# A change to a kernel

A Trainium2 kernel in Tile for eight cores. Each change is traced through the code before it is run; then its result is given, and at the end why.

## The inputs

From the reference program:

~~~python
kernel_name = 'mk_xattn_ffn_d2_seqx_r4_96589d'
~~~

The reference program's inputs, by name, type and shape, before any split over the cores:

~~~text
x: bfloat16 [4, 1024, 256]
ctx_1024: bfloat16 [4, 77, 256]
L0_xattn_Wq: bfloat16 [256, 256]
L0_xattn_bq: bfloat16 [256]
L0_xattn_Wk: bfloat16 [256, 256]
L0_xattn_bk: bfloat16 [256]
L0_xattn_Wv: bfloat16 [256, 256]
L0_xattn_bv: bfloat16 [256]
L0_xattn_Wo: bfloat16 [256, 256]
L0_xattn_bo: bfloat16 [256]
L0_ffn_gate: bfloat16 [256, 8]
L0_ffn_W1: bfloat16 [8, 256, 512]
L0_ffn_b1: bfloat16 [8, 512]
L0_ffn_W2: bfloat16 [8, 512, 256]
L0_ffn_b2: bfloat16 [8, 256]
L1_xattn_Wq: bfloat16 [256, 1024]
L1_xattn_Wk: bfloat16 [256, 1024]
L1_xattn_Wv: bfloat16 [256, 1024]
L1_xattn_Wo: bfloat16 [1024, 256]
L1_xattn_bo: bfloat16 [256]
L1_xattn_q_gamma: bfloat16 [64]
L1_xattn_q_beta: bfloat16 [64]
L1_xattn_k_gamma: bfloat16 [64]
L1_xattn_k_beta: bfloat16 [64]
L1_ffn_gate_w: bfloat16 [8, 256]
L1_ffn_w1: bfloat16 [8, 256, 1024]
L1_ffn_b1: bfloat16 [8, 1024]
L1_ffn_w2: bfloat16 [8, 1024, 256]
L1_ffn_b2: bfloat16 [8, 256]
~~~

## The kernel

This version passes the check below. Parts that the changes do not touch are left out, as marked.

~~~python
import concourse.bass as bass
import concourse.tile as tile
from concourse import mybir, replica_groups
from concourse.libnrt import PhysicalAddress
from contextlib import ExitStack
ACT = mybir.ActivationFunctionType
ALU = mybir.AluOpType
AX = mybir.AxisListType
F32 = mybir.dt.float32
BF = mybir.dt.bfloat16
GROUP = [list(range(8))]
def input_shard_spec():
    return {
        "x": (("core_a", "core_b"), "hbm", None),
        "ctx_1024": (("core_a", "core_b"), None, None),
    }
class Task:
    def __init__(self, gen, prio, after=(), lat=0.0):
        self.gen, self.prio, self.after, self.lat = gen, prio, list(after), lat
        self.ready, self.done = 0.0, None
def run_tasks(tasks):
    now = 0.0
# ... lines 23 to 43 left out
def kernel(tc, ins, outs):
    nc = tc.nc
    out = outs[0]
    V, S, G, T = nc.vector, nc.scalar, nc.gpsimd, nc.tensor
    P = 128
    SC = 77
    with ExitStack() as es:
        cst = es.enter_context(tc.sbuf_pool(name="cst", bufs=1))
        wk = es.enter_context(tc.sbuf_pool(name="wk", bufs=2))
        xp = es.enter_context(tc.sbuf_pool(name="xp", bufs=4))
        hp = es.enter_context(tc.sbuf_pool(name="hp", bufs=3))
        p1 = es.enter_context(tc.psum_pool(name="p1", bufs=4))
        p2 = es.enter_context(tc.psum_pool(name="p2", bufs=2))
        S.preload_act_table_set("natural_log_exp_and_others")
        pid = nc.partition_id()
        def loadw(name, src, shape, eng=nc.sync):
            t = cst.tile(shape, BF, name=name)
            eng.dma_start(out=t[:], in_=src)
            return t
        kd = "(k p) n -> p k n"
        ident = cst.tile([P, P], BF, name="ident")
        G.memset(ident[:], 0.0)
        G.affine_select(out=ident[:], in_=ident[:], compare_op=ALU.not_equal, fill=1.0, base=0,
                        pattern=[[-1, P]], channel_multiplier=1)
        xr = cst.tile([P, 4, 256], BF, name="xr", tag="xr")
        xv = ins["x"][0].rearrange("(h p t) d -> h p t d", h=2, t=2)
        nc.sync.dma_start(out=xr[:, 0:2], in_=xv[0])
        ctx = cst.tile([SC, 256], BF, name="ctx")
        nc.scalar.dma_start(out=ctx[:], in_=ins["ctx_1024"][0])
        nc.sync.dma_start(out=xr[:, 2:4], in_=xv[1])
        w0 = cst.tile([P, 4, 2, 256], BF, name="w0", tag="W0")
        wk0 = w0[:, 0]
        nc.sync.dma_start(out=wk0, in_=ins["L0_xattn_Wk"].rearrange(kd, p=P))
        wq0 = w0[:, 1]
        nc.sync.dma_start(out=wq0, in_=ins["L0_xattn_Wq"].rearrange(kd, p=P))
        wv0 = w0[:, 2]
        nc.sync.dma_start(out=wv0, in_=ins["L0_xattn_Wv"].rearrange(kd, p=P))
        rowa = cst.tile([4, P], BF, name="rowa")
        r2 = "(a b) -> a b"
        nc.sync.dma_start(out=rowa[0:2, :], in_=ins["L0_xattn_bq"].rearrange(r2, b=P))
        nc.sync.dma_start(out=rowa[2:4, :], in_=ins["L0_xattn_bk"].rearrange(r2, b=P))
        brow = cst.tile([P, 3, 256], BF, name="brow")
        V.memset(brow[:], 0.0)
        for i, n in enumerate(["L0_xattn_bv", "L0_xattn_bo", "L1_xattn_bo"]):
            nc.sync.dma_start(out=brow[0:1, i, :], in_=ins[n].rearrange("(a b) -> a b", a=1))
        bv0, bo0, bo1 = brow[:, 0, :], brow[:, 1, :], brow[:, 2, :]
        wk1 = loadw("wk1", ins["L1_xattn_Wk"].rearrange(kd, p=P), [P, 2, 1024])
        rows = cst.tile([104, P], BF, name="rows")
        V.memset(rows[96:104, :], 0.0)
        for i, n in enumerate(["q_gamma", "q_beta", "k_gamma", "k_beta"]):
            nc.sync.dma_start(out=rows[96 + i:97 + i, :].rearrange("a (c d) -> a c d", c=2),
                              in_=ins["L1_xattn_" + n].rearrange("(a c d) -> a c d", a=1, c=1).broadcast_to((1, 2, 64)))
        nc.sync.dma_start(out=rows[0:32, :], in_=ins["L0_ffn_b1"].rearrange("e (a b) -> (e a) b", b=P))
        nc.sync.dma_start(out=rows[32:96, :], in_=ins["L1_ffn_b1"].rearrange("e (a b) -> (e a) b", b=P))
        b2p = cst.tile([P, 2, 256], BF, name="b2p")
        V.memset(b2p[:], 0.0)
        g1r = cst.tile([P, 256], BF, name="g1r")
        V.memset(g1r[:], 0.0)
        nc.sync.dma_start(out=g1r[0:8, :], in_=ins["L1_ffn_gate_w"][:, :])
        wv1 = loadw("wv1", ins["L1_xattn_Wv"].rearrange(kd, p=P), [P, 2, 1024])
        wo0 = w0[:, 3]
        nc.sync.dma_start(out=wo0, in_=ins["L0_xattn_Wo"].rearrange(kd, p=P))
        g0 = loadw("g0", ins["L0_ffn_gate"].rearrange(kd, p=P), [P, 2, 8])
        nc.sync.dma_start(out=b2p[0:8, 0, :], in_=ins["L0_ffn_b2"][:, :])
        nc.sync.dma_start(out=b2p[0:8, 1, :], in_=ins["L1_ffn_b2"][:, :])
        w10 = cst.tile([P, 8, 2, 512], BF, name="w10", tag="A")
        w20 = cst.tile([P, 8, 4, 256], BF, name="w20", tag="B")
        def load_ffn0(e):
            nc.sync.dma_start(out=w10[:, e:e + 2], in_=ins["L0_ffn_W1"][e:e + 2].rearrange("e (k p) n -> p e k n", p=P))
            nc.sync.dma_start(out=w20[:, e:e + 2], in_=ins["L0_ffn_W2"][e:e + 2].rearrange("e (k p) n -> p e k n", p=P))
        load_ffn0(0)
        w11 = cst.tile([P, 8, 2, 1024], BF, name="w11")
        w21 = cst.tile([P, 8, 8, 256], BF, name="w21")
        eps = cst.tile([P, 1], F32, name="eps")
        V.memset(eps[:], 1e-5)
        ones = cst.tile([P, P], BF, name="ones")
        V.memset(ones[:], 1.0)
        mk8 = cst.tile([P, 8], BF, name="mk8")
        V.memset(mk8[:], 1.0)
        G.affine_select(out=mk8[:], in_=mk8[:], compare_op=ALU.is_ge, fill=0.0, base=0,
                        pattern=[[-16, 8]], channel_multiplier=1)
        G.affine_select(out=mk8[:], in_=mk8[:], compare_op=ALU.is_ge, fill=0.0, base=15,
                        pattern=[[16, 8]], channel_multiplier=-1)
        def rstd(var_ap, np_, n, scale=1.0, name="rs"):
            v = wk.tile([P, 16], F32, name=name + "v", tag="rsv", bufs=3)
            r = wk.tile([P, 16], F32, name=name, tag="rs", bufs=3)
            S.activation(out=v[0:np_, 0:n], in_=var_ap, func=ACT.Ln, bias=eps[0:np_, 0:1], scale=scale)
            S.activation(out=r[0:np_, 0:n], in_=v[0:np_, 0:n], func=ACT.Exp, scale=-0.5)
            return r
        def ln_half(xh, xT, name, xn=None, pool=None):
            mv = wk.tile([P, 2, 2], F32, name="mv", tag="mv")
            for i in range(2):
                st = wk.tile([P, 6], F32, name="st", tag="st")
                V.bn_stats(out=st[:], in_=xh[:, i, :])
                V.bn_aggr(out=mv[:, i, :], in_=st[:])
            rs = rstd(mv[:, :, 1], P, 2)
            if xn is None:
                xn = wk.tile([P, 2, 256], BF, name="xn", tag="xn", bufs=1)
            for i in range(2):
                V.tensor_scalar(out=xn[:, i, :], in0=xh[:, i, :], scalar1=mv[:, i, 0:1],
                                scalar2=rs[:, i:i + 1], op0=ALU.subtract, op1=ALU.mult)
            yield 0.0, 3.0
            pt = pool("pt", [P, 2, 256], BF) if pool else p1.tile([P, 2, 256], BF, name="pt", tag="a")
            for k in range(2):
                for i in range(2):
                    T.transpose(pt[:, k, i * P:(i + 1) * P], xn[:, i, k * P:(k + 1) * P], ident[:])
            S.copy(out=xT[:], in_=pt[:])
            yield 0.25, 0.8
        def drain(g):
            for _ in g:
                pass
        wrm = wk.tile([P, 512], BF, name="wrm", tag="tT", bufs=2)
        V.memset(wrm[:], 0.0)
        def warm(n):
            pw = p2.tile([P, 512], F32, name="pw", tag="up")
            for _ in range(n):
                T.matmul(pw[:], lhsT=wrm[:, 0:P], rhs=wrm[:], start=True, stop=True)
        warm(5)
        blockA = ExitStack()
        stat = cst.tile([P, 2, 10], F32, name="stat")
        V.memset(stat[:], 1.0)
        peer = cst.tile([P, 2, 10], F32, name="peer")
        ccA = blockA.enter_context(tc.collective(replica_groups=GROUP, alternate_barrier_sems=True, shared_outs=[peer[:]], sems=1))
        xT0 = [wk.tile([P, 2, 256], BF, name=f"xT0{h}", tag="xT", bufs=4) for h in range(2)]
        lg = [ln_half(xr[:, 2 * h:2 * h + 2], xT0[h], "a0") for h in range(2)]
        next(lg[0])
        pc = p1.tile([P, 4], BF, name="pc", tag="a")
        T.transpose(pc[:], rowa[:], ident[0:4, 0:4])
        cols0 = cst.tile([P, 4], F32, name="cols0")
        pcx = p1.tile([P, 2, 80], BF, name="pcx", tag="a")
        for k in range(2):
            T.transpose(pcx[:, k, 0:SC], ctx[:, k * P:(k + 1) * P], ident[0:SC, 0:SC])
        cT = cst.tile([P, 2, SC], BF, name="cT")
        S.copy(out=cT[:], in_=pcx[:, :, 0:SC])
        S.copy(out=cols0[:], in_=pc[:])
        S.mul(out=cols0[:, 0:2], in_=cols0[:, 0:2], mul=0.25)
        next(lg[0])
        next(lg[1])
        cTr = cst.tile([P, 2, 17, SC], BF, name="cTr", tag="cTr")
        kbd = cst.tile([P, 2, 8, SC], BF, name="kbd", tag="kbd")
        for j in range(2):
            pk = p1.tile([P, SC], F32, name="pk", tag="a")
            for k in range(2):
                T.matmul(pk[:], lhsT=wk0[:, k, j * P:(j + 1) * P], rhs=cT[:, k, :], start=k == 0, stop=k == 1)
            kT = wk.tile([P, SC], BF, name="kT", tag="kT")
            S.activation(out=kT[:], in_=pk[:], func=ACT.Identity, bias=cols0[:, 2 + j:3 + j])
            V.tensor_tensor(out=kbd[:, j], in0=kT[:, None, :].broadcast_to((P, 8, SC)),
                            in1=mk8[:, :, None].broadcast_to((P, 8, SC)), op=ALU.mult)
        next(lg[1])
        for k in range(2):
            G.tensor_copy(out=cTr[:, k], in_=cT[:, k, None, :].broadcast_to((P, 17, SC)))
        M = cst.tile([P, 10, 16], F32, name="M")
        G.memset(M[:], 1.0)
        G.affine_select(out=M[:], in_=M[:], compare_op=ALU.is_ge, fill=0.0, base=0,
                        pattern=[[128, 10], [-77, 16]], channel_multiplier=1)
        G.affine_select(out=M[:], in_=M[:], compare_op=ALU.is_ge, fill=0.0, base=76,
                        pattern=[[-128, 10], [77, 16]], channel_multiplier=-1)
        qT = wk.tile([P, 2, 512], BF, name="qT0", tag="tT", bufs=2)
        for j in range(2):
            pq = p1.tile([P, 512], F32, name="pq", tag="a")
            for h in range(2):
                for k in range(2):
                    T.matmul(pq[:, h * 256:(h + 1) * 256], lhsT=wq0[:, k, j * P:(j + 1) * P], rhs=xT0[h][:, k, :],
                             start=k == 0, stop=k == 1)
            S.activation(out=qT[:, j, :], in_=pq[:], func=ACT.Identity, bias=cols0[:, j:j + 1], scale=0.25)
        NR = [128, 128, 128, 128, 104]
        E0a = cst.tile([P, 2, 5, 512], BF, name="E0", tag="Z")
        E0 = [E0a[:, j] for j in range(2)]
        for j in range(2):
            for t in range(5):
                n = NR[t]
                c = j * 5 + t
                ps = p1.tile([P, 512], F32, name="ps", tag="a")
                T.matmul(ps[0:n, :], lhsT=kbd[:, j].rearrange("p h s -> p (h s)")[:, t * P:t * P + n],
                         rhs=qT[:, j, :], start=True, stop=True)
                V.tensor_reduce(out=stat[0:n, 0, c:c + 1], in_=ps[0:n, :], axis=AX.X, op=ALU.max, negate=True)
                S.activation(out=E0[j][0:n, t, :], in_=ps[0:n, :], func=ACT.Exp, bias=stat[0:n, 0, c:c + 1],
                             accum_out=stat[0:n, 1, c:c + 1])
        me_of = {}
        for c in range(128):
            pa = PhysicalAddress.from_phys(c)
            me_of[pa.to_logical()] = pa
        for arm in tc.SwitchCoreId([mybir.EngineType.Pool], n=128):
            pr = replica_groups.get_hbm_peer(arm.pa)
            ccA.remote_dma(peer[:], stat[:], remote_sem=ccA.sems[0], pid=pr.peer_pid, routing_id=pr.peer_routing_id,
# ... lines 229 to 231 left out
        wq1 = cst.tile([P, 2, 1024], BF, name="wq1")
        wo1 = cst.tile([P, 8, 256], BF, name="wo1")
        late0 = {}
        kbd1 = cst.tile([P, 8, 2, SC], BF, name="kbd1", tag="kbd")
# ... lines 236 to 239 left out
        vbd1 = cst.tile([P, 10, 3, 65], BF, name="vbd1", tag="vbd")
        bk = cst.tile([P, 16, SC], BF, name="bk")
        brep = cst.tile([P, P], BF, name="brep")
        eye16 = cst.tile([P, 16], F32, name="eye16")
        G.memset(eye16[:], 0.0)
        G.affine_select(out=eye16[:], in_=eye16[:], compare_op=ALU.not_equal, fill=1.0, base=0,
                        pattern=[[-1, 16]], channel_multiplier=1)
        sdp = [cst.tile([P, P], BF, name=f"sdp{i}") for i in range(2)]
        for i in range(2):
            G.memset(sdp[i][:], 0.0)
        sel2 = cst.tile([P, 2], BF, name="sel2")
# ... lines 251 to 253 left out
        HB = [(0, 6), (6, 12), (12, 16)]
        cols = cst.tile([P, 104], F32, name="cols")
        g1 = cst.tile([P, 2, 8], BF, name="g1")
        pc = p1.tile([P, 104], BF, name="pc1", tag="a")
        T.transpose(pc[:], rows[:], ident[0:104, 0:104])
        S.copy(out=cols[:], in_=pc[:])
        S.mul(out=cols[:, 98:100], in_=cols[:, 98:100], mul=0.125)
        pg = p1.tile([P, 2, P], BF, name="pg", tag="a")
        for k in range(2):
            T.transpose(pg[:, k, :], g1r[:, k * P:(k + 1) * P], ident[:])
        V.tensor_copy(out=g1[:], in_=pg[:, :, 0:8])
        def ctx_side():
            kn = wk.tile([P, 16, 64], BF, name="kn", tag="an")
            kc = hp.tile([SC, 16, 64], BF, name="kc", tag="h")
            ksq = hp.tile([SC, 16, 64], BF, name="ksq", tag="h")
            km = cst.tile([SC, 16], F32, name="km")
            pk1 = [p2.tile([SC, 512], F32, name="pk1", tag=["dn", "ac"][n], bufs=1) for n in range(2)]
            for n in range(2):
                for k in range(2):
                    T.matmul(pk1[n][:], lhsT=cT[:, k, :], rhs=wk1[:, k, n * 512:(n + 1) * 512], start=k == 0, stop=k == 1)
            for n in range(2):
                hv = pk1[n][:].rearrange("p (h d) -> p h d", d=64)
                m_ = km[:, n * 8:n * 8 + 8]
                V.reduce_sum(out=m_, in_=hv, axis=AX.X)
                V.tensor_scalar(out=m_, in0=m_, scalar1=1.0 / 64, scalar2=None, op0=ALU.mult)
                V.tensor_tensor(out=kc[:, n * 8:n * 8 + 8], in0=hv, in1=m_[:, :, None].broadcast_to((SC, 8, 64)), op=ALU.subtract)
            S.activation(out=ksq[:], in_=kc[:], func=ACT.Square)
            ks = cst.tile([SC, 16], F32, name="ks")
            V.reduce_sum(out=ks[:], in_=ksq[:], axis=AX.X)
            krs = rstd(ks[:], SC, 16, scale=1.0 / 64, name="krs")
            G.tensor_tensor(out=kn[0:SC], in0=kc[:], in1=krs[0:SC, :, None].broadcast_to((SC, 16, 64)), op=ALU.mult)
            for i in range(10):
                n, nh = NT1[i], hi[i] - lo[i] + 1
                pv = p2.tile([P, 3, 64], F32, name="pv1", tag=["dn", "ac"][i % 2], bufs=1)
                for k in range(2):
                    T.matmul(pv[0:n, 0:nh, :], lhsT=cTr[:, k].rearrange("p h s -> p (h s)")[:, i * P:i * P + n],
                             rhs=wv1[:, k, lo[i] * 64:(hi[i] + 1) * 64], start=k == 0, stop=k == 1)
                G.tensor_copy(out=vbd1[:, i, 0:nh, 64], in_=M[:, i, lo[i]:hi[i] + 1])
                vt = wk.tile([P, 3, 64], BF, name="vt", tag="vt")
                S.copy(out=vt[0:n, 0:nh], in_=pv[0:n, 0:nh, :])
                G.tensor_tensor(out=vbd1[0:n, i, 0:nh, 0:64], in0=vt[0:n, 0:nh],
                                in1=M[0:n, i, lo[i]:hi[i] + 1, None].broadcast_to((n, nh, 64)), op=ALU.mult)
                yield 0.2, 0.1
            pkt = p1.tile([P, 8, SC + 1], BF, name="pkt", tag="a")
            for c in range(8):
                T.transpose(pkt[:, c, 0:SC], kn[0:SC].rearrange("p h d -> p (h d)")[:, c * P:(c + 1) * P], ident[0:SC, 0:SC])
            for hh in range(2):
                r = slice(hh * 64, hh * 64 + 64)
                S.activation(out=kbd1[r, :, hh, :], in_=pkt[r, :, 0:SC], func=ACT.Identity,
                             bias=cols[r, 99:100], scale=cols[r, 98:99])
            yield 0.5, 1.0
            V.tensor_copy(out=brep[:], in_=cols[:, 97:98].broadcast_to((P, P)))
            for (h0, h1) in HB:
                pb_ = p1.tile([P, 6, SC], F32, name="pbk", tag="a")
                for c in range(h0 // 2, h1 // 2):
                    T.matmul(pb_[:, c * 2 - h0:c * 2 - h0 + 2, :], lhsT=brep[:], rhs=kbd1[:, c], start=True, stop=True)
                V.tensor_tensor(out=bk[:, h0:h1], in0=pb_[:, 0:h1 - h0, :], in1=eye16[:, h0:h1, None].broadcast_to((P, h1 - h0, SC)), op=ALU.mult)
            yield 0.6, 0.0
        def centre_wq():
            for k in range(2):
                wm = wk.tile([P, 16], F32, name="wm", tag="wm")
                V.tensor_copy(out=wm[:, 0:1], in_=x2[0][:, 0, 0:1])
                wv = wq1[:, k, :].rearrange("p (h d) -> p h d", h=16)
                V.reduce_sum(out=wm[:], in_=wv, axis=AX.X)
                V.tensor_scalar(out=wm[:], in0=wm[:], scalar1=1.0 / 64, scalar2=None, op0=ALU.mult)
                G.tensor_tensor(out=wv, in0=wv, in1=wm[:, :, None].broadcast_to((P, 16, 64)), op=ALU.subtract)
                yield 0.0, 1.5
        gb = [cst.tile([P, 2, P], BF, name=f"gb{h}") for h in range(2)]
        for h in range(2):
            G.memset(gb[h][:], 0.0)
        def softmax_gate(xT, g):
            pl = p1.tile([P, 2, 8], F32, name="pl", tag="a")
            for i in range(2):
                for k in range(2):
                    T.matmul(pl[:, i, :], lhsT=xT[:, k, i * P:(i + 1) * P], rhs=g[:, k, :], start=k == 0, stop=k == 1)
            m8 = wk.tile([P, 2, 8], F32, name="m8", tag="m8")
            for i in range(2):
                V.max(out=m8[:, i, :], in_=pl[:, i, :])
            pr_ = wk.tile([P, 2, 8], F32, name="prb", tag="prb")
            V.tensor_tensor(out=pr_[:], in0=pl[:], in1=m8[:, :, 0:1].broadcast_to((P, 2, 8)), op=ALU.subtract)
            S.activation(out=pr_[:], in_=pr_[:], func=ACT.Exp)
            return pl, m8, pr_
        def gates0(xT, h, Gt):
            pl, m8, pr_ = softmax_gate(xT, g0)
            mk = wk.tile([P, 2, 8], F32, name="mk0", tag="mk0")
            V.tensor_tensor(out=mk[:], in0=pl[:], in1=m8[:, :, 1:2].broadcast_to((P, 2, 8)), op=ALU.is_ge)
            sm = wk.tile([P, 2], F32, name="sm", tag="sm")
            V.reduce_sum(out=sm[:], in_=pr_[:], axis=AX.X)
            V.reciprocal(out=sm[:], in_=sm[:])
            V.tensor_tensor(out=pr_[:], in0=pr_[:], in1=sm[:, :, None].broadcast_to((P, 2, 8)), op=ALU.mult)
            V.tensor_tensor(out=Gt[:], in0=mk[:], in1=pr_[:], op=ALU.mult)
            V.reduce_sum(out=sm[:], in_=Gt[:], axis=AX.X)
            V.tensor_scalar(out=sm[:], in0=sm[:], scalar1=1e-12, scalar2=None, op0=ALU.max)
            V.reciprocal(out=sm[:], in_=sm[:])
            V.tensor_tensor(out=Gt[:], in0=Gt[:], in1=sm[:, :, None].broadcast_to((P, 2, 8)), op=ALU.mult)
            V.tensor_copy(out=gb[h][:, :, 0:8], in_=Gt[:])
        gTs = [cst.tile([P, 2, P], BF, name=f"gT{h}") for h in range(2)]
        def expert_cols(h, late_=False):
            pgt = p2.tile([P, 2, P], BF, name="pgt", tag="dn", bufs=1) if late_ else p1.tile([P, 2, P], BF, name="pgt", tag="a")
            for i in range(2):
                T.transpose(pgt[:, i, :], gb[h][:, i, :], ident[:])
            S.copy(out=gTs[h][:], in_=pgt[:])
        def prelude0(h):
            x1 = late0["x1"]
            yield from ln_half(x1[h], xT1[h], "f")
            gates0(xT1[h], h, G0[h])
            yield 0.2, 2.5
            expert_cols(h)
            yield 0.15, 0.5
            pb = p1.tile([P, 2, 256], F32, name="pb", tag="a")
            for i in range(2):
                T.matmul(pb[:, i, :], lhsT=gTs[h][:, i, :], rhs=b2p[:, 0, :], start=True, stop=True)
            V.tensor_tensor(out=x2[h][:], in0=pb[:], in1=x1[h][:], op=ALU.add)
            yield 0.25, 0.3
        def ffn(xTs, h_, w1, w2, cb, nh, Gt, accs):
# ... lines 369 to 371 left out
            for e in range(9):
                ht = hp.tile([P, nh, 256], BF, name="h", tag="h") if e < 8 else None
                for i2 in range(4 if e == 8 else max(4, nh // 2)):
                    if e < 8 and i2 < nh // 2:
                        ph = p2.tile([P, 2, 256], F32, name="ph", tag="up")
# ... lines 377 to 380 left out
                        for u in range(2):
                            i = i2 * 2 + u
                            S.activation(out=ht[:, i, :], in_=ph[:, u, :], func=ACT.Relu, bias=cols[:, cb + e * nh + i:cb + e * nh + i + 1])
                        yield 0.46, 0.0
                    if prev is not None:
                        pe_, ph_ = prev
                        i, part = i2 // 2, i2 % 2
                        if i2 == 0:
                            py = p2.tile([P, 2, 256], F32, name="py", tag="dn" if e % 2 else "ac", bufs=1)
                        for k in range(part * nh // 2, (part + 1) * nh // 2):
                            T.matmul(py[:, i, :], lhsT=ph_[:, k, i * P:(i + 1) * P], rhs=w2[:, pe_, k, :], start=k == 0, stop=k == nh - 1)
                        if part == 1:
                            V.scalar_tensor_tensor(out=acc[:, i, :], in0=py[:, i, :], scalar=Gt[:, i, pe_:pe_ + 1], in1=acc[:, i, :],
                                                   op0=ALU.mult, op1=ALU.add)
                        yield 0.11 * nh / 2, 0.0
                prev = (e, ht)
        qTh, qrs = {}, {}
        def attn1_q(h):
            yield from ln_half(x2[h], xT2[h], "a1")
            qT1 = wk.tile([P, 8, 256], BF, name="qT1", tag="qT1", bufs=1)
            pss = p1.tile([P, 2, 16], F32, name="pss", tag="a")
            for c2 in range(4):
                pq = p1.tile([P, 2, 256], F32, name="pq1", tag="a")
# ... lines 404 to 407 left out
                sq = wk.tile([P, 2, 256], BF, name="sq", tag="sq", bufs=2)
                S.activation(out=sq[:], in_=pq[:], func=ACT.Square)
                V.tensor_scalar(out=qT1[:, c2 * 2:c2 * 2 + 2, :], in0=pq[:], scalar1=cols[:, 96:97], scalar2=None, op0=ALU.mult)
                yield 0.5, 0.0
                for u in range(2):
                    c = c2 * 2 + u
                    for i in range(2):
                        T.matmul(pss[:, i, c * 2:c * 2 + 2], lhsT=sq[:, u, i * P:(i + 1) * P], rhs=sel2[:], start=True, stop=True)
                yield 0.2, 0.0
            v = wk.tile([P, 2, 16], F32, name="qvar", tag="qvar")
            S.activation(out=v[:], in_=pss[:], func=ACT.Ln, bias=eps[:], scale=1.0 / 64)
            rs = wk.tile([P, 2, 16], F32, name="rsq", tag="rsq")
            S.activation(out=rs[:], in_=v[:], func=ACT.Exp, scale=-0.5)
            for i in range(2):
                S.activation(out=sdp[i][:, 0:16], in_=v[:, i], func=ACT.Exp, scale=0.5)
            qTh[h], qrs[h] = qT1, rs
            yield 0.0, 0.3
        def attn1(h_, i, lat):
            xh, qTt, rs = x2[h_], qTh[h_], qrs[h_][:, i]
            psd = p1.tile([P, P], BF, name="psd", tag="a")
            T.transpose(psd[:], sdp[i][:], ident[:])
            sdT = wk.tile([P, P], BF, name="sdT", tag="sdT")
            S.copy(out=sdT[:], in_=psd[:])
            yield 0.1, 0.4
            E = wk.tile([P, 16, SC], BF, name="E", tag="E")
            mx = wk.tile([P, 16], F32, name="mxh", tag="mxh")
            for (h0, h1) in HB:
                nh = h1 - h0
                psc = p1.tile([P, 6, SC], F32, name="psc", tag="a")
# ... lines 437 to 440 left out
                sc = wk.tile([P, 6, SC], F32, name="sc", tag="sc", bufs=3)
                V.tensor_tensor(out=sc[:, 0:nh], in0=psc[:, 0:nh, :], in1=rs[:, h0:h1, None].broadcast_to((P, nh, SC)), op=ALU.mult)
                V.reduce_max(out=mx[:, h0:h1], in_=sc[:, 0:nh], axis=AX.X)
                E_ = G if h0 == 0 else V
# ... lines 445 to 448 left out
            ET = wk.tile([P, 10, P], BF, name="ET", tag="ET")
            Ef = E[:].rearrange("p h s -> p (h s)")
            for (a, b) in ((0, 5), (5, 10)):
                pet = p1.tile([P, 5, P], BF, name="pet", tag="a")
# ... lines 453 to 462 left out
            an = wk.tile([P, 16, 64], BF, name="an", tag="an")
            rc = wk.tile([P, 16], F32, name="rc", tag="rc")
# ... lines 465 to 467 left out
            for h in range(16):
                if h == HB[bi][0]:
                    pav = p1.tile([P, 6, 65], F32, name="pav", tag="a")
# ... lines 471 to 483 left out
            pat = p1.tile([P, 8, P], BF, name="pat", tag="a")
            for c in range(8):
                T.transpose(pat[:, c, :], an[:].rearrange("p h d -> p (h d)")[:, c * P:(c + 1) * P], ident[:])
            aT = wk.tile([P, 8, P], BF, name="aT", tag="tT", bufs=2)
            S.copy(out=aT[:], in_=pat[:])
            yield 0.5, 1.3 * lat
            po = p1.tile([P, 256], F32, name="po1", tag="a")
# ... lines 491 to 496 left out
            def __init__(self, make):
                self.make = make
            def __missing__(self, k):
                self[k] = self.make(k)
                return self[k]
        def half_T(n):
            return Lazy(lambda h: wk.tile([P, 2, 256], BF, name=f"{n}{h}", tag="xT", bufs=4))
        def half_x(n):
            return Lazy(lambda h: xp.tile([P, 2, 256], F32, name=f"{n}{h}", tag="xs"))
        xT1, xT2, xT3 = half_T("xT1"), half_T("xT2"), half_T("xT3")
        x2, x3 = half_x("x2"), half_x("x3")
        G0 = [cst.tile([P, 2, 8], F32, name=f"G0{h}") for h in range(2)]
        P0 = [Task(prelude0(h), 1 + 0.1 * h) for h in range(2)]
        C = Task(ctx_side(), 3, P0)
# ... lines 511 to 518 left out
        NB = 9
        W = NB * P
        F16 = mybir.dt.float16
        I32 = mybir.dt.int32
        idf = cst.tile([P, P], F16, name="idf")
        i8 = cst.tile([P, 8], F32, name="i8")
        c8 = cst.tile([P, 2, 8], F32, name="c8")
        pcol = cst.tile([P, NB], F32, name="pcol")
        xn3 = [cst.tile([P, 2, 256], BF, name="xn30"), None]
        mk1_ = cst.tile([P, 4, 8], F32, name="mk1_")
        rk = cst.tile([P, 4, 8], F32, name="rk")
        cn = cst.tile([P, 2, 2, 8], F32, name="cn")
        wtok = cst.tile([P, 4], F32, name="wtok")
        kp = cst.tile([P, 4], F32, name="kp")
        tri = cst.tile([P, P], BF, name="tri")
        onef = cst.tile([P, P], F16, name="onef")
        lt = cst.tile([P, 8], F32, name="lt")
        zz = cst.tile([P, P], BF, name="zz")
        bo = cst.tile([P, 2, 8], F32, name="bo")
        late = {}
        def consts1():
# ... lines 540 to 550 left out
            ltm = cst.tile([P, 15], F32, name="ltm")
# ... lines 552 to 555 left out
        def open_late():
            ixp = cst.tile([P, W + 512], F16, name="ixp", tag="cTr")
            late["ixp"] = ixp
            G.iota(ixp[:, 0:W], pattern=[[1, W]], base=0, channel_multiplier=0, allow_small_or_imprecise_dtypes=True)
            cev = cst.tile([P, 8, 8], F16, name="cev")
            G.memset(cev[:], 0.0)
            a = cst.tile([P, 8, 4, 256], BF, name="allf", tag="B")
            rt = cst.tile([P, 2 * 2 * W + NB * 256], BF, name="rt", tag="A")
            late["PG"] = [rt[:, h * 2 * W:(h + 1) * 2 * W].rearrange("p (t s) -> p t s", t=2) for h in range(2)]
            late["y"] = rt[:, 4 * W:].rearrange("p (b d) -> p b d", b=NB)
            late["xs"] = cst.tile([P, 2, 2, W], BF, name="xs", tag="Z")
# ... lines 567 to 570 left out
        def prelude1(h):
            if h:
                xn3[1] = cst.tile([P, 2, 256], BF, name="xn31", tag="xr")
            other = (lambda n, shape, dt: p2.tile(shape, dt, name=n, tag="dn" if n == "pt" else "ac", bufs=1)) if h == 0 else None
            yield from ln_half(x3[h], xT3[h], "f", xn3[h], other)
            r = slice(2 * h, 2 * h + 2)
            pl = other("pl", [P, 2, 8], F32) if h == 0 else p1.tile([P, 2, 8], F32, name="pl", tag="a")
# ... lines 578 to 580 left out
            m8 = wk.tile([P, 2, 8], F32, name="m8", tag="m8")
            ix = wk.tile([P, 2, 8], mybir.dt.uint32, name="ix", tag="ix")
# ... lines 583 to 585 left out
            ixf = wk.tile([P, 2], F32, name="ixf", tag="ixf")
# ... lines 587 to 589 left out
            cb = wk.tile([P, 8], BF, name="cb", tag="cb")
            V.tensor_tensor(out=cb[:], in0=mk1_[:, 2 * h], in1=mk1_[:, 2 * h + 1], op=ALU.add)
            pr_ = wk.tile([P, 2, 8], F32, name="prb", tag="prb")
# ... lines 593 to 596 left out
            pcn = p1.tile([P, 2, 8], F32, name="pcn", tag="a")
# ... lines 598 to 602 left out
            ge = wk.tile([P, 2, 8], F32, name="ge", tag="ge")
# ... lines 604 to 608 left out
            pos = wk.tile([P, 2], F32, name="pos", tag="pos")
            V.reduce_sum(out=pos[:], in_=ge[:], axis=AX.X)
            PG = late["PG"][h]
            for i in range(2):
                V.tensor_scalar(out=PG[:, i, :], in0=late["ixp"][:, 0:W], scalar1=pos[:, i:i + 1], scalar2=None, op0=ALU.is_equal)
            posh = wk.tile([P, 2], F16, name="posh", tag="posh")
            V.tensor_copy(out=posh[:], in_=pos[:])
            V.tensor_copy(out=cn[:, h, 1], in_=pcn[:, 1])
            ov = wk.tile([P, 8], F32, name="ov", tag="ov")
            V.scalar_tensor_tensor(out=ov[:], in0=cn[:, h, 1], scalar=128.0, in1=i8[:], op0=ALU.is_gt, op1=ALU.mult)
            ei = wk.tile([P, 1], I32, name="ei", tag="ei")
# ... lines 620 to 622 left out
        def load_over(h):
            ev = nc.values_load(late["ei", h][0:1, 0:1], engines=[mybir.EngineType.SP, mybir.EngineType.Pool], min_val=0, max_val=7)
            s1 = cst.tile([P, 2, 1024], BF, name=f"s1{h}", tag=["wk1", "wq1"][h])
            s2 = cst.tile([P, 8, 256], BF, name=f"s2{h}", tag=["wv1", "wo1"][h])
            nc.sync.dma_start(out=s1[:], in_=ins["L1_ffn_w1"][bass.ds(ev, 1)].rearrange("e (k p) n -> p (e k) n", p=P))
            nc.sync.dma_start(out=s2[:], in_=ins["L1_ffn_w2"][bass.ds(ev, 1)].rearrange("e (k p) n -> p (e k) n", p=P))
            G.tensor_copy(out=bo[:, h, :], in_=cols[:, 32:96].rearrange("p (e i) -> p e i", e=8)[:, bass.ds(ev, 1), :].rearrange("p e i -> p (e i)"))
            late["s", h] = (s1, s2)
        def side1(h):
# ... lines 632 to 636 left out
            V.tensor_copy(out=gb[h][:, :, 0:8], in_=mk1_[:, 2 * h:2 * h + 2])
            expert_cols(h, True)
            ppos = p2.tile([P, 256], F32, name="ppos", tag="dn", bufs=1)
            for i in range(2):
                T.matmul(ppos[:, i * P:(i + 1) * P], lhsT=late["posh", h][:, i:i + 1].broadcast_to((P, P)), rhs=idf[:], start=True, stop=True)
            S.copy(out=late["ixp"][:, W + h * 256:W + (h + 1) * 256], in_=ppos[:])
            yield 0.4, 0.5
        def sparse_ffn(h):
            PG, y, xs = late["PG"][h], late["y"], late["xs"][:, h]
            for q in range(3):
                c = slice(q * 384, q * 384 + 384)
                for k in range(2):
                    pg_ = p2.tile([P, 384], F32, name="pgx", tag="up")
                    for i in range(2):
                        T.matmul(pg_[:], lhsT=xn3[h][:, i, k * P:(k + 1) * P], rhs=PG[:, i, c], start=i == 0, stop=i == 1)
                    if k == 0:
                        S.copy(out=xs[:, k, c], in_=pg_[:])
                    else:
                        V.tensor_copy(out=xs[:, k, c], in_=pg_[:])
                yield 0.8, 0.3 if q else 0.0
            acc = p2.tile([P, 2, 256], F32, name="acc", tag="ac", bufs=1)
            T.matmul(acc[:].rearrange("p a b -> p (a b)"), lhsT=zz[:], rhs=b2p[:].rearrange("p a b -> p (a b)"), start=True, stop=False)
            for i in range(2):
                T.matmul(acc[:, i, :], lhsT=gTs[h][:, i, :], rhs=b2p[:, 1, :], start=False, stop=False)
            posB = late["ixp"][:, W + h * 256:W + (h + 1) * 256]
            def back(blk, last):
                PT = wk.tile([P, 256], BF, name="PT", tag="PT", bufs=2)
                V.tensor_scalar(out=PT[:], in0=posB, scalar1=pcol[:, blk:blk + 1], scalar2=None, op0=ALU.is_equal)
                for i in range(2):
                    T.matmul(acc[:, i, :], lhsT=PT[:, i * P:(i + 1) * P], rhs=y[:, blk, :], start=False, stop=last and i == 1)
            def down(blk, ht):
                w2 = w21[:, blk] if blk < 8 else late["s", h][1]
                py = p2.tile([P, 256], F32, name="pyb", tag="dn", bufs=1)
                for k in range(8):
                    T.matmul(py[:], lhsT=ht[:, k, :], rhs=w2[:, k, :], start=k == 0, stop=k == 7)
                V.tensor_copy(out=y[:, blk, :], in_=py[:])
            prev, prev2 = None, None
            for blk in [0, 1, 2, 3, 4, 5, 8, 6, 7]:
                w1 = w11[:, blk] if blk < 8 else late["s", h][0]
                ht = hp.tile([P, 8, P], BF, name="hs", tag="h")
                for q in range(2):
                    ph = p2.tile([P, 4, P], F32, name="phs", tag="up")
# ... lines 679 to 682 left out
                    for u in range(4):
                        i = q * 4 + u
                        bcol = cols[:, 32 + blk * 8 + i:33 + blk * 8 + i] if blk < 8 else bo[:, h, i:i + 1]
                        if h == 0 or u % 2 == 0:
                            S.activation(out=ht[:, i, :], in_=ph[:, u, :], func=ACT.Relu, bias=bcol)
                        else:
                            V.tensor_scalar(out=ht[:, i, :], in0=ph[:, u, :], scalar1=bcol, scalar2=0.0, op0=ALU.add, op1=ALU.max)
                    yield 0.55, 0.0
# ... lines 691 to 693 left out
                if prev2 is not None:
                    back(prev2, False)
                    yield 0.27, 0.0
                prev2 = prev[0] if prev is not None else None
                prev = (blk, ht)
            down(*prev)
            back(prev2, False)
            back(prev[0], True)
            if h == 0:
                x4 = xp.tile([P, 2, 256], F32, name="x4", tag="xs")
                for i in range(2):
                    S.activation(out=x4[:, i, :], in_=acc[:, i, :], func=ACT.Copy, scale=wtok[:, i:i + 1])
                late["x4"] = x4
            else:
                late["acc"] = acc
            yield 1.7, 0.5
        def count():
            cc, cev = late["cc"], late["cev"]
            cnt = cst.tile([P, 8], F16, name="cnt")
# ... lines 713 to 717 left out
            for t in (2, 3):
                V.tensor_tensor(out=rk[:, t], in0=rk[:, t], in1=cn[:, 0, 1], op=ALU.add)
            V.tensor_tensor(out=cev[:], in0=cev[:], in1=lt[:, :, None].broadcast_to((P, 8, 8)), op=ALU.mult)
            pcv = p1.tile([P, 8, 8], F32, name="pcv", tag="a")
            T.matmul(pcv[:], lhsT=onef[:], rhs=cev[:], start=True, stop=True)
            offs = cst.tile([P, 8], F32, name="offs")
            V.reduce_sum(out=offs[:], in_=pcv[:].rearrange("p r e -> p e r"), axis=AX.X)
            kk = cst.tile([P, 4, 8], F32, name="kk")
            V.tensor_tensor(out=kk[:], in0=rk[:], in1=offs[:, None, :].broadcast_to((P, 4, 8)), op=ALU.add)
            V.tensor_scalar(out=kk[:], in0=kk[:], scalar1=640.0, scalar2=None, op0=ALU.is_lt)
            V.tensor_tensor(out=kk[:], in0=kk[:], in1=mk1_[:], op=ALU.mult)
            V.reduce_sum(out=kp[:], in_=kk[:], axis=AX.X)
            V.tensor_tensor(out=wtok[:, 2:4], in0=wtok[:, 2:4], in1=kp[:, 2:4], op=ALU.mult)
            yield 0.0, 0.1
        def combine(t):
            a = late["allf"]
            h, i = t // 2, t % 2
            src, sc_ = (late["x4"], kp[:, t:t + 1]) if h == 0 else (late["acc"], wtok[:, t:t + 1])
            V.scalar_tensor_tensor(out=a[:, 0, t, :], in0=src[:, i, :], scalar=sc_, in1=x3[h][:, i, :], op0=ALU.mult, op1=ALU.add)
        def send(t):
            a, cc = late["allf"], late["cc"]
            h, i = t // 2, t % 2
            for arm in tc.SwitchCoreId([mybir.EngineType.Pool, mybir.EngineType.SP], n=128):
# ... lines 741 to 743 left out
                if me:
                    m = replica_groups.get_dma_mask_from_physical(arm.pa.phys, root.phys)
                    cc.remote_dma(a[:, me, t, :], a[:, 0, t, :], remote_sem=cc.sems[1 + t],
                                  pid=root.pnc, routing_id=root.rid, dma_engine_mask=m)
                else:
                    tot = sum(replica_groups.get_dma_mask_from_physical(me_of[base + r].phys, arm.pa.phys).bit_count() for r in range(1, 8))
                    cc.wait_inc(cc.sems[1 + t], tot, acquire=[a[:, :, t, :]])
                    nc.sync.dma_start(out=out[:, :, :].rearrange("b (c h p t) d -> h t p (b c) d", c=2, h=2, t=2)[h][i],
                                      in_=a[:, :, t, :])
        def overload(h):
            load_over(h)
            yield 0.0, 0.0
        def blk(name):
            return tc.block(name=name, schedule_with_timeline_sim=True)
        def front(g):
            for v in g:
                if v[0] == "cut":
                    return
                yield v
# ... lines 763 to 765 left out
        with blk("b1"):
            with tc.manual_schedule(engines={mybir.EngineType.SP}):
                V.tensor_copy(out=w10[0:1, 2, 0, 0:1], in_=peer[0:1, 0, 0:1])
                load_ffn0(2)
                load_ffn0(4)
                load_ffn0(6)
                nc.sync.dma_start(out=wq1[:], in_=ins["L1_xattn_Wq"].rearrange(kd, p=P))
                nc.sync.dma_start(out=wo1[:], in_=ins["L1_xattn_Wo"].rearrange(kd, p=P))
                for e in range(8):
                    nc.sync.dma_start(out=w11[:, e], in_=ins["L1_ffn_w1"][e].rearrange("(k p) n -> p k n", p=P))
                    nc.sync.dma_start(out=w21[:, e], in_=ins["L1_ffn_w2"][e].rearrange("(k p) n -> p k n", p=P))
            warm(8)
            vbd = cst.tile([P, 2, 5, P], BF, name="vbd", tag="vbd")
            G.memset(vbd[:, :, 4, :], 0.0)
            for t in range(5):
                n = NR[t]
                pv = p1.tile([P, 256], F32, name="pv", tag="a")
                for k in range(2):
                    T.matmul(pv[0:n, :], lhsT=cTr[:, k].rearrange("p h s -> p (h s)")[:, t * P:t * P + n],
                             rhs=wv0[:, k, :], start=k == 0, stop=False)
                T.matmul(pv[0:n, :], lhsT=ones[:, 0:n], rhs=bv0, start=False, stop=True)
                V.tensor_tensor(out=vbd[0:n, :, t, :].rearrange("p j (h d) -> p j h d", h=8),
                                in0=pv[0:n, :].rearrange("p (j h d) -> p j h d", j=2, h=8),
                                in1=M[0:n, t, None, 0:8, None].broadcast_to((n, 2, 8, 16)), op=ALU.mult)
            gm = cst.tile([P, 10], F32, name="gm")
            V.tensor_tensor(out=gm[:], in0=stat[:, 0], in1=peer[:, 0], op=ALU.min)
            dd = cst.tile([P, 2, 10], F32, name="dd")
            V.tensor_tensor(out=dd[:, 0], in0=gm[:], in1=stat[:, 0], op=ALU.subtract)
            V.tensor_tensor(out=dd[:, 1], in0=gm[:], in1=peer[:, 0], op=ALU.subtract)
            S.activation(out=dd[:], in_=dd[:], func=ACT.Exp)
            den = cst.tile([P, 2, 10], F32, name="den")
            V.tensor_tensor(out=den[:, 0], in0=dd[:, 0], in1=stat[:, 1], op=ALU.mult)
            V.tensor_tensor(out=den[:, 1], in0=dd[:, 1], in1=peer[:, 1], op=ALU.mult)
            V.tensor_tensor(out=den[:, 0], in0=den[:, 0], in1=den[:, 1], op=ALU.add)
            V.reciprocal(out=den[:, 0], in_=den[:, 0])
            V.tensor_tensor(out=dd[:, 0], in0=dd[:, 0], in1=den[:, 0], op=ALU.mult)
            for j in range(2):
                V.tensor_tensor(out=vbd[:, j], in0=vbd[:, j], in1=dd[:, 0, j * 5:j * 5 + 5, None].broadcast_to((P, 5, P)), op=ALU.mult)
            aT0 = wk.tile([P, 2, 512], BF, name="aT0", tag="tT", bufs=2)
            for j in range(2):
                pa_ = p1.tile([P, 512], F32, name="pa", tag="a")
                for t in range(5):
                    n = NR[t]
                    T.matmul(pa_[:], lhsT=vbd[0:n, j, t, :], rhs=E0[j][0:n, t, :], start=t == 0, stop=t == 4)
                if j == 0:
                    S.copy(out=aT0[:, j, :], in_=pa_[:])
                else:
                    V.tensor_copy(out=aT0[:, j, :], in_=pa_[:])
            x1 = [xp.tile([P, 2, 256], F32, name=f"x1{h}", tag="xs") for h in range(2)]
            late0["x1"] = x1
            for h in range(2):
                po = p1.tile([P, 2, 256], F32, name="po", tag="a")
                for i in range(2):
                    t = h * 2 + i
                    for k in range(2):
                        T.matmul(po[:, i, :], lhsT=aT0[:, k, t * P:(t + 1) * P], rhs=wo0[:, k, :], start=k == 0, stop=False)
                    T.matmul(po[:, i, :], lhsT=ones[:], rhs=bo0, start=False, stop=True)
                V.tensor_tensor(out=x1[h][:], in0=po[:], in1=xr[:, 2 * h:2 * h + 2], op=ALU.add)
            run_tasks(P0)
# ... lines 825 to 833 left out
        LO = Task(overload(0), 1.4, [P1r])
        SI = [Task(side1(0), 6, [P1r]), Task(side1(1), 6, [P1])]
        FF = Task(sparse_ffn(0), 12, [P1r, SI[0], LO])
# ... lines 837 to 864 left out
~~~

## The check

Each version is built for the chip and then run in the instruction-level simulator with its race detector on. The run must end, and the outputs must be finite and agree with the reference within bounds. A version can fail by a data race, a semaphore race, a deadlock, NaN or inf, wrong values, a read of memory that it has not written, or a refusal by the build. The simulator fills memory that was never written with NaN and refuses most reads of bytes that still belong to an earlier tile. Tile gives a tile its slot at its first write; tiles of one tag take their slots in the order in which the code first writes them, while other ready work may be reordered; a deadlock over slots is found when the kernel is built.

## Change 1, to the kernel above

~~~diff
--- before.py
+++ after.py
@@ -207,6 +207,18 @@
                              start=k == 0, stop=k == 1)
             S.activation(out=qT[:, j, :], in_=pq[:], func=ACT.Identity, bias=cols0[:, j:j + 1], scale=0.25)
         NR = [128, 128, 128, 128, 104]
+        vbd = cst.tile([P, 2, 5, P], BF, name="vbd")
+        G.memset(vbd[:, :, 4, :], 0.0)
+        def values0(t):
+            n = NR[t]
+            pv = p2.tile([P, 256], F32, name="pv", tag="up")
+            for k in range(2):
+                T.matmul(pv[0:n, :], lhsT=cTr[:, k].rearrange("p h s -> p (h s)")[:, t * P:t * P + n],
+                         rhs=wv0[:, k, :], start=k == 0, stop=False)
+            T.matmul(pv[0:n, :], lhsT=ones[:, 0:n], rhs=bv0, start=False, stop=True)
+            V.tensor_tensor(out=vbd[0:n, :, t, :].rearrange("p j (h d) -> p j h d", h=8),
+                            in0=pv[0:n, :].rearrange("p (j h d) -> p j h d", j=2, h=8),
+                            in1=M[0:n, t, None, 0:8, None].broadcast_to((n, 2, 8, 16)), op=ALU.mult)
         E0a = cst.tile([P, 2, 5, 512], BF, name="E0", tag="Z")
         E0 = [E0a[:, j] for j in range(2)]
         for j in range(2):
@@ -219,6 +231,8 @@
                 V.tensor_reduce(out=stat[0:n, 0, c:c + 1], in_=ps[0:n, :], axis=AX.X, op=ALU.max, negate=True)
                 S.activation(out=E0[j][0:n, t, :], in_=ps[0:n, :], func=ACT.Exp, bias=stat[0:n, 0, c:c + 1],
                              accum_out=stat[0:n, 1, c:c + 1])
+                if j == 0:
+                    values0(t)
         me_of = {}
         for c in range(128):
             pa = PhysicalAddress.from_phys(c)
@@ -272,16 +286,7 @@
                 for k in range(2):
                     T.matmul(pk1[n][:], lhsT=cT[:, k, :], rhs=wk1[:, k, n * 512:(n + 1) * 512], start=k == 0, stop=k == 1)
             for n in range(2):
-                hv = pk1[n][:].rearrange("p (h d) -> p h d", d=64)
-                m_ = km[:, n * 8:n * 8 + 8]
-                V.reduce_sum(out=m_, in_=hv, axis=AX.X)
-                V.tensor_scalar(out=m_, in0=m_, scalar1=1.0 / 64, scalar2=None, op0=ALU.mult)
-                V.tensor_tensor(out=kc[:, n * 8:n * 8 + 8], in0=hv, in1=m_[:, :, None].broadcast_to((SC, 8, 64)), op=ALU.subtract)
-            S.activation(out=ksq[:], in_=kc[:], func=ACT.Square)
-            ks = cst.tile([SC, 16], F32, name="ks")
-            V.reduce_sum(out=ks[:], in_=ksq[:], axis=AX.X)
-            krs = rstd(ks[:], SC, 16, scale=1.0 / 64, name="krs")
-            G.tensor_tensor(out=kn[0:SC], in0=kc[:], in1=krs[0:SC, :, None].broadcast_to((SC, 16, 64)), op=ALU.mult)
+                S.copy(out=kc[:, n * 8:n * 8 + 8], in_=pk1[n][:].rearrange("p (h d) -> p h d", d=64))
             for i in range(10):
                 n, nh = NT1[i], hi[i] - lo[i] + 1
                 pv = p2.tile([P, 3, 64], F32, name="pv1", tag=["dn", "ac"][i % 2], bufs=1)
@@ -294,6 +299,15 @@
                 G.tensor_tensor(out=vbd1[0:n, i, 0:nh, 0:64], in0=vt[0:n, 0:nh],
                                 in1=M[0:n, i, lo[i]:hi[i] + 1, None].broadcast_to((n, nh, 64)), op=ALU.mult)
                 yield 0.2, 0.1
+            V.tensor_copy(out=km[:, 0:1], in_=x2[0][0:SC, 0, 0:1])
+            V.reduce_sum(out=km[:], in_=kc[:], axis=AX.X)
+            V.tensor_scalar(out=km[:], in0=km[:], scalar1=1.0 / 64, scalar2=None, op0=ALU.mult)
+            G.tensor_tensor(out=kc[:], in0=kc[:], in1=km[:, :, None].broadcast_to((SC, 16, 64)), op=ALU.subtract)
+            S.activation(out=ksq[:], in_=kc[:], func=ACT.Square)
+            ks = cst.tile([SC, 16], F32, name="ks")
+            V.reduce_sum(out=ks[:], in_=ksq[:], axis=AX.X)
+            krs = rstd(ks[:], SC, 16, scale=1.0 / 64, name="krs")
+            G.tensor_tensor(out=kn[0:SC], in0=kc[:], in1=krs[0:SC, :, None].broadcast_to((SC, 16, 64)), op=ALU.mult)
             pkt = p1.tile([P, 8, SC + 1], BF, name="pkt", tag="a")
             for c in range(8):
                 T.transpose(pkt[:, c, 0:SC], kn[0:SC].rearrange("p h d -> p (h d)")[:, c * P:(c + 1) * P], ident[0:SC, 0:SC])
@@ -775,18 +789,6 @@
                     nc.sync.dma_start(out=w11[:, e], in_=ins["L1_ffn_w1"][e].rearrange("(k p) n -> p k n", p=P))
                     nc.sync.dma_start(out=w21[:, e], in_=ins["L1_ffn_w2"][e].rearrange("(k p) n -> p k n", p=P))
             warm(8)
-            vbd = cst.tile([P, 2, 5, P], BF, name="vbd", tag="vbd")
-            G.memset(vbd[:, :, 4, :], 0.0)
-            for t in range(5):
-                n = NR[t]
-                pv = p1.tile([P, 256], F32, name="pv", tag="a")
-                for k in range(2):
-                    T.matmul(pv[0:n, :], lhsT=cTr[:, k].rearrange("p h s -> p (h s)")[:, t * P:t * P + n],
-                             rhs=wv0[:, k, :], start=k == 0, stop=False)
-                T.matmul(pv[0:n, :], lhsT=ones[:, 0:n], rhs=bv0, start=False, stop=True)
-                V.tensor_tensor(out=vbd[0:n, :, t, :].rearrange("p j (h d) -> p j h d", h=8),
-                                in0=pv[0:n, :].rearrange("p (j h d) -> p j h d", j=2, h=8),
-                                in1=M[0:n, t, None, 0:8, None].broadcast_to((n, 2, 8, 16)), op=ALU.mult)
             gm = cst.tile([P, 10], F32, name="gm")
             V.tensor_tensor(out=gm[:], in0=stat[:, 0], in1=peer[:, 0], op=ALU.min)
             dd = cst.tile([P, 2, 10], F32, name="dd")
@@ -799,14 +801,16 @@
             V.tensor_tensor(out=den[:, 0], in0=den[:, 0], in1=den[:, 1], op=ALU.add)
             V.reciprocal(out=den[:, 0], in_=den[:, 0])
             V.tensor_tensor(out=dd[:, 0], in0=dd[:, 0], in1=den[:, 0], op=ALU.mult)
+            vbs = cst.tile([P, 2, 5, P], BF, name="vbs", tag="vbd")
             for j in range(2):
-                V.tensor_tensor(out=vbd[:, j], in0=vbd[:, j], in1=dd[:, 0, j * 5:j * 5 + 5, None].broadcast_to((P, 5, P)), op=ALU.mult)
+                E_ = G if j else V
+                E_.tensor_tensor(out=vbs[:, j], in0=vbd[:, j], in1=dd[:, 0, j * 5:j * 5 + 5, None].broadcast_to((P, 5, P)), op=ALU.mult)
             aT0 = wk.tile([P, 2, 512], BF, name="aT0", tag="tT", bufs=2)
             for j in range(2):
                 pa_ = p1.tile([P, 512], F32, name="pa", tag="a")
                 for t in range(5):
                     n = NR[t]
-                    T.matmul(pa_[:], lhsT=vbd[0:n, j, t, :], rhs=E0[j][0:n, t, :], start=t == 0, stop=t == 4)
+                    T.matmul(pa_[:], lhsT=vbs[0:n, j, t, :], rhs=E0[j][0:n, t, :], start=t == 0, stop=t == 4)
                 if j == 0:
                     S.copy(out=aT0[:, j, :], in_=pa_[:])
                 else:
~~~

### Trace

1. The hunks in order.
 - Hunk 1: a new `vbd` from `cst` (bufs=1), `name="vbd"`, no `tag=`; a memset of `vbd[:, :, 4, :]`; a function `values0(t)` with PSUM `pv` in `p2` tag `"up"`.
 - Hunk 2: `values0(t)` is called inside the score loop for `j == 0`, t = 0..4.
 - Hunk 3: in `ctx_side`, the mean and variance chain is replaced by an `S.copy` of each `pk1[n]` into `kc`.
 - Hunk 4: that chain returns after the ten `vbd1` steps, with a first write of `km[:, 0:1]` from `x2[0]`.
 - Hunk 5: the old `vbd` (`tag="vbd"`) and its loop leave block b1.
 - Hunk 6: a new `vbs`, `tag="vbd"`, receives `vbd * dd`, with j = 0 on VectorE and j = 1 on GpSimd; the attention matmul reads `vbs`.

2. Hunk 1 and 2, contents of `vbd`. For t = 0..3, n = 128, so the tensor_tensor fills all partitions of `vbd[:, :, t, :]`. For t = 4, n = 104 and partitions 104..127 come from the memset. The inputs `cTr`, `wv0`, `ones`, `bv0` and `M` are all written earlier in the text (`G.tensor_copy(out=cTr...)`, the `wv0` DMA, the `ones` memset, the `brow` memset and row DMA, the two selects on `M`). Every byte that `vbs` later reads is therefore written. This closes.

3. Hunk 1, `cTr` columns: t = 4 takes 512..615, and 17 * 77 = 1309 columns exist. M is `[P, 10, 16]`, and `M[0:n, t, None, 0:8, None]` is in range. The output of `pv` is 256 fp32, 1 KiB, within one bank. The group has `start` at k = 0 and closes with the `ones` matmul; no second group is open in that tile. This closes.

4. Tag `"up"` in `p2` has two slots. Five `pv` tiles follow the `pw` tile of `warm(5)`. Each `pv` is read once by VectorE and then released, so pv(2) waits for the read of an earlier one, which depends on nothing in `pv(2)`. No cycle arises here. The move from `p1` tag `"a"` leaves four slots for `ps`.

5. Hunk 3 and 4. `kc` is BF `[SC, 16, 64]`; n = 0 fills heads 0..7 and n = 1 heads 8..15, from fp32 PSUM on ScalarE into SBUF, which is legal. `km[:, 0:1]` takes an fp32 element of `x2[0]`, and then `V.reduce_sum(out=km[:])` overwrites all 16 columns, so the copy only orders the work after `x2[0]`. `x2[0]` is written by `prelude0(0)`, and `C = Task(ctx_side(), 3, P0)` starts after P0. The Pool subtraction is on SBUF only, which suits the engine, since the Trainium skill's page "PSUM — Partial Sum Buffer" allows GpSimd no PSUM operand. In-place `kc` with the same pattern for in0 and out is elementwise. Rounding `kc` to bf16 before the mean alters small bits only.

6. Does holding `kc` over the ten yields block tag `"h"` (three slots)? If FFN tiles interleave, `kc`, one `ht` and the previous `ht` can fill the slots when `ksq` asks for one. The previous `ht` is released by `T.matmul` reads whose inputs are `ph_` and `w2`, not `ksq`; those are ready work that may go ahead. No cycle is shown by the printed lines. `run_tasks` and parts of `ffn` are left out, so the actual interleaving is not visible.

7. Hunk 5 and 6, slots. What tag does the new `vbd` carry, having no `tag=`? The default tag is the tile's name. The kernel's own text agrees: `loadw` makes `cst.tile(shape, BF, name=name)` from a variable `t`, and `wk1`, `wk0`-style weights loaded that way stay live together with bufs=1, so the variable `t` cannot be the tag. `load_over` then asks for `tag=["wk1", "wq1"][h]` and `["wv1", "wo1"][h]`, reusing those untagged tiles by name. For `vbd` the variable and the name are both `vbd`, so either reading gives tag `"vbd"`.

8. So tag `"vbd"` in `cst` with one slot now has three tiles: `vbd`, `vbs` (`tag="vbd"`) and `vbd1` (`tag="vbd"`). Sizes per partition are 2 * 5 * 128 * 2 = 2560 bytes for `vbd` and `vbs`, and 10 * 3 * 65 * 2 = 3900 for `vbd1`; the single slot is sized to the largest and does not hold two at once.

9. Run by hand.
 - First write of the new `vbd`: the memset of `[:, :, 4, :]` takes the slot.
 - `values0(0)` to `values0(4)` write the rest.
 - The last readers of `vbd` are the two tensor_tensors of hunk 6, `in0=vbd[:, 0]` and `in0=vbd[:, 1]`. The slot's release depends on both.
 - First write of `vbs`: `E_.tensor_tensor(out=vbs[:, 0], in0=vbd[:, 0], ...)`, j = 0 on VectorE. It needs a slot of tag `"vbd"`, and the only one is held by `vbd`.
 - `vbd` is free only after this same instruction has read it, and after j = 1 on GpSimd, which also writes `vbs`.
 The instruction waits for a release that waits for the instruction. Reordering cannot help: both writers of `vbs` are readers of `vbd`.

10. Did the old code meet this? There `vbd` was scaled in place (`out=vbd[:, j], in0=vbd[:, j]`), so one tile held the slot until the `pa_` matmuls, and `vbd1` followed in `ctx_side`. The need for two live tiles under the tag is new. The order of `vbd1` against them could be altered only by writes in left-out lines, and it does not loosen the cycle between `vbd` and `vbs`.

11. Remaining places in hunk 6: `E_ = G if j else V` reads SBUF bf16 and fp32 `dd`, legal on both engines. `vbs[0:n, j, t, :]` with n = 104 at t = 4 stays in written rows. The matmul operand is bf16 as before. SBUF growth is nil under the shared tag, so no space sum is needed.

12. Weighing. The hunks in `ctx_side` and `values0` close on content, legality and order. The slot cycle at the first write of `vbs` is certain on every schedule, because the source and the destination of one instruction are two tiles of a one-slot tag. It is found when the kernel is built, before any value is computed. The forecast is a deadlock over the `"vbd"` slot; the remaining doubt is only whether an untagged named tile shares the tag spelled like its name, which the `wk1` and `wq1` reuse supports.

Verdict before the run: it deadlocks (chance of passing: 6 in 100).

### Result

The version deadlocked.

~~~text
concourse.bass_interp.DeadlockException: Deadlock detected!
Tile vbs_720 (needed by I-722, InstTensorTensor from kernel.py::807) is waiting for a slot of tag 'vbd' of pool 'cst' (bufs=1); all of that tag's slots are held by vbd_278.
Tile pv1_902 (needed by I-903, InstMatmult from kernel.py::294) is waiting for a slot of tag 'dn' of pool 'p2' (bufs=1); all of that tag's slots are held by pv1_888.
Tile vt_892 (needed by I-893, InstTensorCopy from kernel.py::298) is waiting for a slot of tag 'vt' (without tag= or offset=, a tile's tag is its name) of pool 'wk' (bufs=2); all of that tag's slots are held by vt_878, vt_885.
Tile pv1_909 (needed by I-910, InstMatmult from kernel.py::294) is waiting for a slot of tag 'ac' of pool 'p2' (bufs=1); all of that tag's slots are held by pv1_895.
If the tiles on a line above must be live at the same time, raise bufs= for their tag or give some of them another tag.
Core 0, ins I-725, InstMatmult from kernel.py::813 deadlocked waiting for instruction I-721, InstTensorTensor from kernel.py::807 to complete in instruction I-725
Core 0, ins I-726, InstMatmult from kernel.py::813 deadlocked waiting for instruction I-721, InstTensorTensor from kernel.py::807 to complete in instruction I-726
Core 0, ins I-726, InstMatmult from kernel.py::813 deadlocked waiting for instruction I-725, InstMatmult from kernel.py::813 to start in instruction I-726
Core 0, ins I-727, InstMatmult from kernel.py::813 deadlocked waiting for instruction I-726, InstMatmult from kernel.py::813 to start in instruction I-727
Core 0, ins I-730, InstTensorCopy from kernel.py::815 deadlocked waiting for instruction I-729, InstMatmult from /o
~~~

## Trying a fix

Steps 8 and 9 found this fault: `vbs_720` waits for tag 'vbd' of pool 'cst' (bufs=1), held by `vbd_278`, which the waiting I-722 itself reads. The repair must separate their slots; tag "ET" of `wk` already has two slots of 2560 bytes, first used in `attn1`.

~~~diff
--- before.py
+++ after.py
@@ -208,5 +208,5 @@
             S.activation(out=qT[:, j, :], in_=pq[:], func=ACT.Identity, bias=cols0[:, j:j + 1], scale=0.25)
         NR = [128, 128, 128, 128, 104]
-        vbd = cst.tile([P, 2, 5, P], BF, name="vbd")
+        vbd = wk.tile([P, 2, 5, P], BF, name="vbd", tag="ET")
         G.memset(vbd[:, :, 4, :], 0.0)
         def values0(t):
~~~

`vbd` takes one "ET" slot; `vbs` then gets the empty "vbd" slot, and `vbd1` follows once the `pa_` matmuls end. The tile is 10 * 128 * 2 = 2560 bytes, the size of `ET`, so SBUF does not grow. The waits on `pv1` and `vt` should clear with `vbd1`. The longer life of `kc` among the three "h" slots remains the main risk, since the task interleaving is partly left out. Chance of passing: 84 in 100.

The patched version passed the check.

The run confirms that separate slots for `vbd` and `vbs` end the deadlock and that no second fault stood behind it, the "h" slots included; the patched version was not run on a chip. The patch cures the fault and gives up no part of the change; the first `ET` has the other slot, and the scores it comes from depend, through `x2` and `x1`, on the `vbs` products. Placing `vbs` in "ET" instead was not tried here.

## Why change 1 failed

The deciding rule comes from the message: without `tag=` or `offset=`, a tile's tag is its name. A tile first written by an instruction that reads another tile cannot take that tile's slot, because the slot is released only after the read.

In the passing kernel the scaling was in place (`out=vbd[:, j], in0=vbd[:, j]`), so one tile sufficed, and `vbd1` came after it.

On a chip. The build stops while the instructions are being ordered, so no program exists and nothing reaches a chip.

The trace in hindsight. The forecast was right, and step 9 decided it.

Step 7 is false in a side remark: "`wk1`, `wk0`-style weights loaded that way". `wk0` is `w0[:, 0]`, a slice, and is not loaded by `loadw`; `wk1` and `wv1` are.

The sums recount correctly: 2560 and 3900 bytes, and columns 512..615 of 1309.

Step 7 left the default tag as inferred, and the message settles it as the name. Step 6 rested on the left-out `run_tasks` and parts of `ffn`. The patched version keeps the same `kc`, `ksq` and tag `h` code and passed, so no deadlock arises from them there.

To carry over. When an in-place update becomes a product from one tile into another, check the effective tags of both tiles, taking the name where `tag=` is absent. A tag with one slot cannot hold the source and the destination of the same instruction when they are two tiles.
